# Redistributing the delta/du preparation and its high/low split over the Vector, Scalar and Pool engines inside the state-scan loop

A Trainium2 kernel in raw Bass, reviewed for correctness before it was run.

## The reference

~~~python
import numpy as np
import jax
import jax.numpy as jnp
def _softmax(x, axis=-1):
    return jax.nn.softmax(x, axis=axis)
def _gelu(x):
    return jax.nn.gelu(x, approximate=True)
def _silu(x):
    return jax.nn.silu(x)
def _sigmoid(x):
    return jax.nn.sigmoid(x)
def _layernorm(x, axis=-1, eps=1e-05):
    m = jnp.mean(x, axis=axis, keepdims=True)
    v = jnp.var(x, axis=axis, keepdims=True)
    return (x - m) / jnp.sqrt(v + eps)
def _scatter_add(tgt, idx, src, axis=0):
    return tgt.at[idx].add(src)
def _segment_sum(src, seg, n):
    return jax.ops.segment_sum(src, seg, n)
kernel_name = 'mk_flamingo_gated_d1_seqx_r8_a998d9'
def setup_inputs(seed: int=0):
    np.random.seed(seed)
    _w = jnp.asarray
    def _rec_inputs():
        import jax
        import jax.numpy as jnp
        _rk = jax.random.key(seed)
        x = 4.136e-05 + 0.9999 * jax.random.normal(jax.random.fold_in(_rk, 1), (4, 256, 256), jnp.float32)
        _lenS = 256 - jax.random.randint(jax.random.fold_in(_rk, 7), (4,), 0, max(1, 256 // 4) + 1, jnp.int32)
        _lenS2 = 256 - jax.random.randint(jax.random.fold_in(_rk, 8), (4,), 0, max(1, 256 // 4) + 1, jnp.int32)
        _ctx_1024P = jax.random.normal(jax.random.fold_in(_rk, 11), (4, 16, 128), jnp.float32)
        _ctx_1024c = jax.random.dirichlet(jax.random.fold_in(_rk, 511), 0.3 * jnp.ones((16,), jnp.float32), (4, 256))
        _ctx_1024t = jnp.einsum('bsk,bkd->bsd', _ctx_1024c, _ctx_1024P)
        _ctx_1024t = _ctx_1024t * jax.lax.rsqrt(jnp.mean(jnp.square(_ctx_1024t)) + 1e-12) * 0.953939
        ctx_1024 = -0.000292821 + 1.00034 * (_ctx_1024t + 0.3 * jax.random.normal(jax.random.fold_in(_rk, 611), (4, 256, 128), jnp.float32))
        _g = jax.random.normal(jax.random.fold_in(_rk, 9001), (2, 1), jnp.float32)
        _g = jnp.sign(_g) * jnp.maximum(jnp.abs(_g), 1.0) + (_g == 0) * 1.0
        g_xattn = _g[0]
        g_ffn = _g[1]
        return (x, ctx_1024, g_xattn, g_ffn)
    x, ctx_1024, g_xattn, g_ffn = _rec_inputs()
    def _L0_xattn_setup():
        import jax, jax.numpy as jnp
        import numpy as np
        import math
        B, L, DM = (2, 256, 128)
        DS, DC, EXP = (16, 4, 2)
        DI = EXP * DM
        DR = math.ceil(DM / 16)
        DT_MIN, DT_MAX, DT_FLOOR = (0.001, 0.1, 0.0001)
        def _ssm_forward(hidden_states, z, in_proj_w, conv_w, conv_b, x_proj_w, dt_proj_w, dt_proj_b, A_log, D):
            b = hidden_states.shape[0]
            x = jnp.einsum('ed,bld->bel', in_proj_w, hidden_states)
            xp = jnp.pad(x, ((0, 0), (0, 0), (DC - 1, 0)))
            xc = jax.lax.conv_general_dilated(xp, conv_w[:, None, :], window_strides=(1,), padding='VALID', dimension_numbers=('NCH', 'OIH', 'NCH'), feature_group_count=DI)
            u = jax.nn.silu(xc + conv_b[None, :, None])
            x_dbl = jnp.einsum('ke,bel->bkl', x_proj_w, u)
            dt_lo = x_dbl[:, :DR]
            Bm = x_dbl[:, DR:DR + DS]
            Cm = x_dbl[:, DR + DS:]
            delta = jax.nn.softplus(jnp.einsum('er,brl->bel', dt_proj_w, dt_lo) + dt_proj_b[None, :, None])
            A = -jnp.exp(A_log)
            def step(state, xs):
                d_t, B_t, C_t, u_t = xs
                dA = jnp.exp(d_t[..., None] * A)
                state = state * dA + (d_t * u_t)[..., None] * B_t[:, None, :]
                y_t = jnp.einsum('ben,bn->be', state, C_t)
                return (state, y_t)
            xs = (jnp.moveaxis(delta, -1, 0), jnp.moveaxis(Bm, -1, 0), jnp.moveaxis(Cm, -1, 0), jnp.moveaxis(u, -1, 0))
            state0 = jnp.zeros((b, DI, DS), delta.dtype)
            _, ys = jax.lax.scan(step, state0, xs)
            y = jnp.moveaxis(ys, 0, -1)
            y = y + D[None, :, None] * u
            y = y * jax.nn.silu(z)
            return jnp.swapaxes(y, 1, 2)
        key = jax.random.key(seed)
        ks = jax.random.split(key, 8)
        hidden_states = jax.random.normal(ks[0], (B, L, DM), jnp.float32)
        z = jax.random.normal(ks[1], (B, DI, L), jnp.float32)
        in_proj_w = jax.random.normal(ks[2], (DI, DM), jnp.float32) * DM ** (-0.5)
        conv_w = jax.random.normal(ks[3], (DI, DC), jnp.float32) * DC ** (-0.5)
        conv_b = jnp.zeros((DI,), jnp.float32)
        x_proj_w = jax.random.normal(ks[4], (DR + 2 * DS, DI), jnp.float32) * DI ** (-0.5)
        dt_std = DR ** (-0.5)
        dt_proj_w = jax.random.uniform(ks[5], (DI, DR), jnp.float32, -dt_std, dt_std)
        dt = jnp.exp(jax.random.uniform(ks[6], (DI,), jnp.float32) * (math.log(DT_MAX) - math.log(DT_MIN)) + math.log(DT_MIN))
        dt = jnp.clip(dt, DT_FLOOR)
        dt_proj_b = dt + jnp.log(-jnp.expm1(-dt))
        A_log = jnp.log(jnp.broadcast_to(jnp.arange(1, DS + 1, dtype=jnp.float32), (DI, DS)))
        D = jnp.ones((DI,), jnp.float32)
        return dict(hidden_states=hidden_states, z=z, in_proj_w=in_proj_w, conv_w=conv_w, conv_b=conv_b, x_proj_w=x_proj_w, dt_proj_w=dt_proj_w, dt_proj_b=dt_proj_b, A_log=A_log, D=D)
    _L0_xattn_all = _L0_xattn_setup()
    _L0_xattn_in = {k: v for k, v in _L0_xattn_all.items() if k in ('in_proj_w', 'conv_w', 'conv_b', 'x_proj_w', 'dt_proj_w', 'dt_proj_b', 'A_log', 'D')}
    del _L0_xattn_all
    def _L0_ffn_setup():
        import jax, jax.numpy as jnp
        import numpy as np
        B, S, D, M, E, K = (4, 256, 256, 512, 8, 2)
        def _routed_moe(x, gate_w, w0, w1, wo):
            T = x.shape[0]
            logits = jnp.einsum('td,de->te', x, gate_w)
            top_logits, top_idx = jax.lax.top_k(logits, K)
            top_w = jax.nn.softmax(top_logits, axis=-1)
            cw = jnp.zeros((T, E), dtype=x.dtype).at[jnp.arange(T)[:, None], top_idx].add(top_w)
            out = jnp.zeros_like(x)
            for e in range(E):
                h = jax.nn.silu(x @ w0[e]) * (x @ w1[e])
                out = out + cw[:, e:e + 1] * (h @ wo[e])
            return out
        key = jax.random.key(seed)
        ks = jax.random.split(key, 5)
        inputs = jax.random.normal(ks[0], (B, S, D), dtype=jnp.float32)
        gate_w = jax.random.normal(ks[1], (D, E), dtype=jnp.float32) * D ** (-0.5)
        w0 = jax.random.normal(ks[2], (E, D, M), dtype=jnp.float32) * D ** (-0.5)
        w1 = jax.random.normal(ks[3], (E, D, M), dtype=jnp.float32) * D ** (-0.5)
        wo = jax.random.normal(ks[4], (E, M, D), dtype=jnp.float32) * M ** (-0.5)
        decoder_segment_ids = jax.random.randint(jax.random.fold_in(key, 1), (B, S), 0, 2).astype(jnp.int32)
        decoder_positions = jnp.tile(jnp.arange(S, dtype=jnp.int32)[None, :], (B, 1))
        return {'inputs': inputs, 'gate_w': gate_w, 'w0': w0, 'w1': w1, 'wo': wo, 'decoder_segment_ids': decoder_segment_ids, 'decoder_positions': decoder_positions}
    _L0_ffn_all = _L0_ffn_setup()
    _L0_ffn_in = {k: v for k, v in _L0_ffn_all.items() if k in ('gate_w', 'w0', 'w1', 'wo', 'decoder_segment_ids', 'decoder_positions')}
    del _L0_ffn_all
    return {'x': x, 'ctx_1024': ctx_1024, 'g_xattn': g_xattn, 'g_ffn': g_ffn, 'L0_xattn_in_proj_w': _L0_xattn_in['in_proj_w'], 'L0_xattn_conv_w': _L0_xattn_in['conv_w'], 'L0_xattn_conv_b': _L0_xattn_in['conv_b'], 'L0_xattn_x_proj_w': _L0_xattn_in['x_proj_w'], 'L0_xattn_dt_proj_w': _L0_xattn_in['dt_proj_w'], 'L0_xattn_dt_proj_b': _L0_xattn_in['dt_proj_b'], 'L0_xattn_A_log': _L0_xattn_in['A_log'], 'L0_xattn_D': _L0_xattn_in['D'], 'L0_ffn_gate_w': _L0_ffn_in['gate_w'], 'L0_ffn_w0': _L0_ffn_in['w0'], 'L0_ffn_w1': _L0_ffn_in['w1'], 'L0_ffn_wo': _L0_ffn_in['wo'], 'L0_ffn_decoder_segment_ids': _L0_ffn_in['decoder_segment_ids'], 'L0_ffn_decoder_positions': _L0_ffn_in['decoder_positions']}
def reference(x, ctx_1024, g_xattn, g_ffn, L0_xattn_in_proj_w, L0_xattn_conv_w, L0_xattn_conv_b, L0_xattn_x_proj_w, L0_xattn_dt_proj_w, L0_xattn_dt_proj_b, L0_xattn_A_log, L0_xattn_D, L0_ffn_gate_w, L0_ffn_w0, L0_ffn_w1, L0_ffn_wo, L0_ffn_decoder_segment_ids, L0_ffn_decoder_positions):
    import jax
    import jax.numpy as jnp
    def _L0_xattn_ref(hidden_states, z, in_proj_w, conv_w, conv_b, x_proj_w, dt_proj_w, dt_proj_b, A_log, D):
        import jax, jax.numpy as jnp
        import numpy as np
        import math
        B, L, DM = (2, 256, 128)
        DS, DC, EXP = (16, 4, 2)
        DI = EXP * DM
        DR = math.ceil(DM / 16)
        DT_MIN, DT_MAX, DT_FLOOR = (0.001, 0.1, 0.0001)
        def _ssm_forward(hidden_states, z, in_proj_w, conv_w, conv_b, x_proj_w, dt_proj_w, dt_proj_b, A_log, D):
            b = hidden_states.shape[0]
            x = jnp.einsum('ed,bld->bel', in_proj_w, hidden_states)
            xp = jnp.pad(x, ((0, 0), (0, 0), (DC - 1, 0)))
            xc = jax.lax.conv_general_dilated(xp, conv_w[:, None, :], window_strides=(1,), padding='VALID', dimension_numbers=('NCH', 'OIH', 'NCH'), feature_group_count=DI)
            u = jax.nn.silu(xc + conv_b[None, :, None])
            x_dbl = jnp.einsum('ke,bel->bkl', x_proj_w, u)
            dt_lo = x_dbl[:, :DR]
            Bm = x_dbl[:, DR:DR + DS]
            Cm = x_dbl[:, DR + DS:]
            delta = jax.nn.softplus(jnp.einsum('er,brl->bel', dt_proj_w, dt_lo) + dt_proj_b[None, :, None])
            A = -jnp.exp(A_log)
            def step(state, xs):
                d_t, B_t, C_t, u_t = xs
                dA = jnp.exp(d_t[..., None] * A)
                state = state * dA + (d_t * u_t)[..., None] * B_t[:, None, :]
                y_t = jnp.einsum('ben,bn->be', state, C_t)
                return (state, y_t)
            xs = (jnp.moveaxis(delta, -1, 0), jnp.moveaxis(Bm, -1, 0), jnp.moveaxis(Cm, -1, 0), jnp.moveaxis(u, -1, 0))
            state0 = jnp.zeros((b, DI, DS), delta.dtype)
            _, ys = jax.lax.scan(step, state0, xs)
            y = jnp.moveaxis(ys, 0, -1)
            y = y + D[None, :, None] * u
            y = y * jax.nn.silu(z)
            return jnp.swapaxes(y, 1, 2)
        return _ssm_forward(hidden_states, z, in_proj_w, conv_w, conv_b, x_proj_w, dt_proj_w, dt_proj_b, A_log, D)
    def _L0_ffn_ref(inputs, gate_w, w0, w1, wo, decoder_segment_ids, decoder_positions):
        import jax, jax.numpy as jnp
        import numpy as np
        B, S, D, M, E, K = (4, 256, 256, 512, 8, 2)
        def _routed_moe(x, gate_w, w0, w1, wo):
            T = x.shape[0]
            logits = jnp.einsum('td,de->te', x, gate_w)
            top_logits, top_idx = jax.lax.top_k(logits, K)
            top_w = jax.nn.softmax(top_logits, axis=-1)
            cw = jnp.zeros((T, E), dtype=x.dtype).at[jnp.arange(T)[:, None], top_idx].add(top_w)
            out = jnp.zeros_like(x)
            for e in range(E):
                h = jax.nn.silu(x @ w0[e]) * (x @ w1[e])
                out = out + cw[:, e:e + 1] * (h @ wo[e])
            return out
        b, s, d = inputs.shape
        x = inputs.reshape(b * s, d)
        out = _routed_moe(x, gate_w, w0, w1, wo)
        return out.reshape(b, s, d)
    x = x + jnp.tanh(g_xattn[0]) * _L0_xattn_ref(ctx_1024, _layernorm(x, axis=-1), L0_xattn_in_proj_w, L0_xattn_conv_w, L0_xattn_conv_b, L0_xattn_x_proj_w, L0_xattn_dt_proj_w, L0_xattn_dt_proj_b, L0_xattn_A_log, L0_xattn_D)
    x = x + jnp.tanh(g_ffn[0]) * _L0_ffn_ref(_layernorm(x, axis=-1), L0_ffn_gate_w, L0_ffn_w0, L0_ffn_w1, L0_ffn_wo, L0_ffn_decoder_segment_ids, L0_ffn_decoder_positions)
    return x
_drawn_inputs = setup_inputs
def setup_inputs(seed=0):
    import zlib
    import numpy as np
    out = dict(_drawn_inputs(seed))
    spreads = {'L0_xattn_conv_b': (0.0, 0.1), 'L0_xattn_D': (1.0, 0.2)}
    factors = {}
    for name, (base, spread) in spreads.items():
        noise = np.random.default_rng([zlib.crc32(name.encode()), seed]).standard_normal(out[name].shape)
        drawn = base * np.exp(spread * noise) if base else spread * noise
        out[name] = jnp.asarray(drawn.astype(out[name].dtype))
    for name, factor in factors.items():
        out[name] = (out[name] * factor).astype(out[name].dtype)
    return out
~~~

## The kernel before

This version passed the check below.

Parts that the change does not touch are left out, as marked.

~~~python
from contextlib import ExitStack
import numpy as np
import concourse.bass as bass
from concourse import mybir
F32 = mybir.dt.float32
F32R = mybir.dt.float32r
I32 = mybir.dt.int32
U32 = mybir.dt.uint32
ALU = mybir.AluOpType
ACT = mybir.ActivationFunctionType
AX_X = mybir.AxisListType.X
P = 128
B, L, DX = 4, 256, 256
DM, DI, DS, DC, DR = 128, 256, 16, 4, 8
E, MH, TOPK = 8, 512, 2
TOK = B * L
NBLK = TOK // P
NQ = 2
QB = B // NQ
QT = QB * L
QBLK = QT // P
CH = P // DS
GRP = 64
NG = DI // GRP
TPG = GRP // CH
TPH = 2 * TPG
SLOTS = (TOK * TOPK - E) // P + E
EPS = 1e-5
PE_POST = (5, 14, 3, 7, 11)
GATE_AT = (20, 36, 52)
RESIDUAL_AT, NORM_AT, XNT_AT, LGT_AT, BEST_AT, PLACE_AT = 40, 46, 50, 54, 58, 62
ROOT_AT = 42
LEAD = 4
ACT_UPPER = [(2 * (c - 2) * 2 + m // 2 * 2 + 2, c, m) for c in (2, 3) for m in range(4)]
POOL_LOWER = [(4, (2, 0)), (8, (2, 2)), (16, (3, 0)), (20, (3, 2))]
DVE_LOWER = [[(6, (2, 1)), (12, (2, 3)), (16, (3, 1))], [(24, (3, 3))]]
AHEAD = 2
RING = 4
def build(nc, x, ctx_1024, g_xattn, g_ffn, in_proj_w, conv_w, conv_b, x_proj_w, dt_proj_w, dt_proj_b,
          A_log, D, gate_w, w0, w1, wo, out):
    stack = ExitStack()
    with stack:
        def sb(name, shape, dt=F32):
            return stack.enter_context(nc.sbuf_tensor(name, shape, dt))
        def sem(name):
            return stack.enter_context(nc.semaphore(name))
        W0 = sb("W0", [P, E, 2, MH])
        W1 = sb("W1", [P, E, 2, MH])
        WO = sb("WO", [P, E, 4, DX])
        early = WO[:, :, :, :].rearrange("p e k n -> p (e k n)")
        taken = [0]
        def early_part(n):
            taken[0] += n
            return early[:, taken[0] - n:taken[0]]
        ctx_sb = early_part(NBLK * DM).rearrange("p (t d) -> p t d", t=NBLK)
        ctxT = early_part(B * (L + DC - 1)).rearrange("p (b l) -> p b l", b=B)
        tapw = early_part(2 * DC * DM).rearrange("p (h k d) -> p h k d", h=2, k=DC)
        tapwT = early_part(2 * DC * P).rearrange("p (h k e) -> p h k e", h=2, k=DC)
        sp_relu, sp_ln, sp_rest = ([early_part(QT) for h in range(2)] for _ in range(3))
        flat = lambda t: t.rearrange("p a b -> p (a b)")
        for terms, buf in ((sp_relu, flat(ctx_sb)), (sp_ln, tapw.rearrange("p h k d -> p (h k d)")), (sp_rest, flat(ctxT))):
            terms += [buf[:, h * QT:(h + 1) * QT] for h in range(2)]
# ... lines 63 to 69 left out
        dA = sb("dA", [P, 2, QT])
        states = sb("states", [P, RING, QT])
        early_two, late_two = states[:, 0:2, :], states[:, 2:4, :]
        hC = sb("hC", [P, 2, QT])
        u = sb("u", [P, NQ, 2, QT])
        xs = sb("xs", [P, NBLK, DX])
        zs = sb("zs", [P, NBLK, DX])
        spread = sb("spread", [P, TPG, P], F32R)
        sum16 = sb("sum16", [P, TPH, P])
        ident = sb("ident", [P, P])
        ones = sb("ones", [P, P])
        before = sb("before", [P, P])
        Aneg = sb("Aneg", [P, NQ * NG * TPG])
        Aexp = sb("Aexp", [P, NG * TPG])
        Alog_sb = sb("Alog_sb", [NG * TPG, P])
        zero = sb("zero", [P, DX])
        xproj_sb = zero[0:DR + 2 * DS, :]
        xprojT_B = sb("xprojT_B", [P, 2, CH, DS])
        xprojT_C = sb("xprojT_C", [P, 2, CH, DS])
        xprojT_dt = sb("xprojT_dt", [P, 2, DR])
        dtw_sb = sb("dtw_sb", [P, 2, DR])
        dtwT = sb("dtwT", [DR, 2, P])
        convw = sb("convw", [P, 2, DC])
        cols = sb("cols", [P, 3, 2])
        vec_rows = sb("vec_rows", [6, P])
        gates = sb("gates", [P, 2])
        tg = sb("tg", [P, 2])
        stats = sb("stats", [P, 2, NBLK, 6])
        mv = sb("mv", [P, 2, NBLK, 2])
        vare = sb("vare", [P, 2, NBLK])
        std = sb("std", [P, 2, NBLK])
        rstd = sb("rstd", [P, 2, NBLK])
        nmr = sb("nmr", [P, NBLK])
        gate_sb = sb("gate_sb", [P, 2, E])
        xnT = sb("xnT", [P, 2, QT])
        lg = sb("lg", [P, QT])
        lgT = lg[0:E, :]
        skip = lg
        ended, begun = (lg[:, k * SLOTS * E:(k + 1) * SLOTS * E].rearrange("p (s e) -> p s e", e=E) for k in range(2))
        logits = sb("logits", [P, NBLK, E])
        top = sb("top", [P, NBLK, 8])
        topi = sb("topi", [P, NBLK, 8], U32)
        topf = sb("topf", [P, NBLK, TOPK])
        iota_e = sb("iota_e", [P, QBLK, E])
        region = sb("region", [P, QBLK, E])
        hot = sb("hot", [P, NQ, TOPK, QBLK, E])
        mask = sb("mask", [P, NQ, QBLK, E])
        rank = sb("rank", [P, NQ, QBLK, E])
# ... lines 118 to 151 left out
        PD = [stack.enter_context(nc.psum_tensor(f"PD{i}", [P, 512], F32)) for i in range(2)]
        PU = [stack.enter_context(nc.psum_tensor(f"PU{i}", [P, 512], F32)) for i in range(2)]
        PY = stack.enter_context(nc.psum_tensor("PY", [P, 2, QT], F32))
        PZ = [stack.enter_context(nc.psum_tensor(f"PZ{i}", [P, 512], F32)) for i in range(2)]
# ... lines 156 to 161 left out
        CONV = [bank[i] for i in (0, 1)]
        XI = [bank[i] for i in (2, 4)]
        DT = [bank[i][0:DR, :] for i in (5, 1)]
        BC = [[bank[6], bank[0]], [bank[5], bank[6]]]
        DRAW = [bank[i] for i in (3, 7, 2, 4)]
        x_slots = nc.dram_tensor("x_slots", [E * TOK, DX], F32, kind="Internal").ap()
        y_slots = nc.dram_tensor("y_slots", [SLOTS * P, DX], F32, kind="Internal").ap()
# ... lines 169 to 174 left out
        taps_ok = [sem("taps_ok0"), sem("taps_ok1")]
        conv_ps, u_ok, dt_ps, dt_ok, bc_ps, draw_ps, abs_ok, relu_ok, sp_exp_ok, sp_ln_ok, one_plus, rest_ok, base_ok = map(
            sem, ("conv_ps", "u_ok", "dt_ps", "dt_ok", "bc_ps", "draw_ps", "abs_ok", "relu_ok", "sp_exp_ok", "sp_ln_ok",
                  "one_plus", "rest_ok", "base_ok"))
        bc_ok = [sem("bc_ok0"), sem("bc_ok1")]
        delta_ok, du_ok, hi_ok, dve_lo = ([sem(f"{n}{c}") for c in range(2 * NQ)] for n in ("delta_ok", "du_ok", "hi_ok", "dve_lo"))
        pool_lo = sem("pool_lo")
        skip_ok, gz_ok, turned_ps = sem("skip_ok"), sem("gz_ok"), sem("turned_ps")
        d_spread, du_spread, exp_done, dbu_done, scan_done, hc_done, y_done = map(
            sem, ("d_spread", "du_spread", "exp_done", "dbu_done", "scan_done", "hc_done", "y_done"))
        zero_ok, zeroed = sem("zero_ok"), sem("zeroed")
        x2_ok, stats2_ok, std2_ok, rstd2_ok, xn_ok, xnT_ps, xnT_ok, lgT_ps, lgT_ok, logit_ps, logit_ok = map(
            sem, ("x2_ok", "stats2_ok", "std2_ok", "rstd2_ok", "xn_ok", "xnT_ps", "xnT_ok", "lgT_ps", "lgT_ok", "logit_ps", "logit_ok"))
        route, mask_ok, rank_ps, rank_out, egap_ok, slots_ok, pos_ok, scattered = map(
            sem, ("route", "mask_ok", "rank_ps", "rank_out", "egap_ok", "slots_ok", "pos_ok", "scattered"))
        table_ok = sem("table_ok")
        gap_ok, cols_ok, ypos_ok = sem("gap_ok"), sem("cols_ok"), sem("ypos_ok")
        x_in = [sem("x_in0"), sem("x_in1")]
# ... lines 193 to 199 left out
        def part_of(c, m):
            k = m % 2
            return (d_parts, du_parts)[m // 2][:, 2 * c + k, :], (delta, du)[m // 2][c], k
        def upper(eng, copy, c, m):
            parts, src, k = part_of(c, m)
            rows = slice(GRP * k, GRP * (k + 1))
            eng.wait_ge((delta_ok, du_ok)[m // 2][c], 1)
            copy(parts[rows, :], src[rows, :]).then_inc(hi_ok[c], 1)
        def lower(eng, c, m, done):
            parts, src, k = part_of(c, m)
            rows, other = slice(GRP * k, GRP * (k + 1)), slice(GRP * (1 - k), GRP * (2 - k))
            eng.wait_ge(hi_ok[c], m + 1)
            eng.tensor_tensor(parts[other, :], src[rows, :], parts[rows, :], ALU.subtract).then_inc(done, 1)
        def delta_and_du(eng, c):
            eng.wait_ge(sp_ln_ok, c + 1)
            eng.wait_ge(base_ok, c + 1)
            eng.tensor_tensor(delta[c], sp_ln[c], sp_rest[c], ALU.add).then_inc(delta_ok[c], 1)
            eng.wait_ge(delta_ok[c], 1)
            eng.tensor_tensor(du[c], delta[c], u[:, c // 2, c % 2, :], ALU.mult).then_inc(du_ok[c], 1)
        @block.sync
        def _(sp):
# ... lines 221 to 230 left out
            for e in range(E):
                sp.dma_start(x_slots[e * TOK:(e + 1) * TOK, :].rearrange("(t p) d -> p t d", p=P),
                             zero[:, :].rearrange("p (o d) -> p o d", o=1).to_broadcast((P, NBLK, DX))).then_inc(zeroed, 16)
            sp.wait_ge(pool_lo, 2 * 2 * NQ)
            for c in range(2 * NQ):
                sp.wait_ge(dve_lo[c], 2)
            for e in range(E):
                sp.dma_start(WO[:, e, :, :], wo[e].rearrange("(k p) n -> p k n", p=P)).then_inc(ld["w"], 16)
# ... lines 239 to 256 left out
        def _(pool):
# ... lines 258 to 265 left out
                                   pattern=[[-CH, TPG], [-1, CH], [0, DS]], channel_multiplier=1).then_inc(consts, 1)
                pool.wait_ge(consts, 4 + part)
            pool.memset(sum16[:, :, :], 1.0).then_inc(consts, 1)
            pool.memset(ones[:, :], 1.0).then_inc(consts, 1)
            pool.memset(before[:, :], 1.0).then_inc(consts, 1)
            pool.memset(carry[:, :, :], 1.0).then_inc(consts, 1)
            pool.wait_ge(consts, 9)
            pool.affine_select(out=sum16[:, :, :], in_=sum16[:, :, :], compare_op=ALU.is_ge, fill=0.0, base=0,
                               pattern=[[DS * CH, TPH], [-DS, P]], channel_multiplier=1).then_inc(consts, 1)
            pool.affine_select(out=before[:, :], in_=before[:, :], compare_op=ALU.is_gt, fill=0.0, base=0,
                               pattern=[[1, P]], channel_multiplier=-1).then_inc(consts, 1)
            pool.memset(carry[:, :, 0:1], 0.0).then_inc(consts, 1)
            for tab, pattern in ((iota_e, [[0, QBLK], [1, E]]), (region, [[0, QBLK], [TOK, E]]), (iota_k, [[0, E], [P, NBLK]]),
                                 (iota_s, [[1, SLOTS], [0, E]])):
                pool.iota(tab[:, :, :], pattern=pattern, base=0, channel_multiplier=0,
                          allow_small_or_imprecise_dtypes=True).then_inc(consts, 1)
            pool.iota(iota_8e[:, :], pattern=[[NBLK, E]], base=0, channel_multiplier=0,
                      allow_small_or_imprecise_dtypes=True).then_inc(consts, 1)
            pool.wait_ge(consts, 17)
            pool.affine_select(out=sum16[:, :, :], in_=sum16[:, :, :], compare_op=ALU.is_ge, fill=0.0, base=DS - 1,
                               pattern=[[-DS * CH, TPH], [DS, P]], channel_multiplier=-1).then_inc(consts, 1)
            pool.wait_ge(smallT_ps, 1)
            pool.memset(zero[:, :], 0.0).then_inc(zero_ok, 1)
            for c in range(2 * NQ):
                pool.wait_ge(relu_ok, c + 1)
                pool.wait_ge(rest_ok, c + 1)
                pool.tensor_tensor(sp_rest[c], sp_relu[c], sp_rest[c], ALU.subtract).then_inc(base_ok, 1)
            delta_and_du(pool, 1)
            pool.wait_ge(du_ok[1], 1)
            for c in range(2):
                for m in range(2):
                    lower(pool, c, m, pool_lo)
                    pool.wait_ge(pool_lo, 2 * c + m + 1)
            delta_and_du(pool, 2)
            pool.sem_inc(hc_done, RING)
            def times_C(q, at, end):
                pool.wait_ge(bc_ok[q], 2)
                with pool.Fori(0, (end - at) // RING) as t:
                    for i in range(RING):
                        n = RING * t + (at + i)
                        pool.wait_ge(scan_done, n + 1 + AHEAD)
                        pool.wait_ge(y_done, n + 1)
                        pool.tensor_tensor(hC[:, i % 2, :], states[:, i, :], C_rep[:, q, :],
                                           ALU.mult).then_inc(hc_done, 1)
            at = 0
            for k, (after, (c, m)) in enumerate(POOL_LOWER):
                times_C(0, at, after)
                pool.wait_ge(hc_done, RING + after)
                lower(pool, c, m, pool_lo)
                pool.wait_ge(pool_lo, 4 + k + 1)
                at = after
            times_C(0, at, 2 * TPH)
            times_C(1, 2 * TPH, 4 * TPH)
            pool.wait_ge(zeroed, 16 * E)
            for q in range(NQ):
                pool.wait_ge(xn_ok, (q + 1) * QBLK)
                pool.wait_ge(pos_ok, q + 1)
                for k in range(TOPK):
                    for r in range(QBLK):
                        pool.indirect_dma_start(out=x_slots, out_offset=bass.IndirectOffsetOnAxis(ap=pos[:, q, k, r:r + 1], axis=0),
                                                in_=xn[:, q * QBLK + r, :], in_offset=None).then_inc(scattered, 16)
            pool.wait_ge(scattered, 16 * TOPK * NBLK)
            for i in range(2):
                pool.wait_ge(y_out[i], 16 * ((SLOTS + 1 - i) // 2))
            pool.wait_ge(ypos_ok, NQ)
            for i in range(NBLK):
                for k in range(TOPK):
                    pool.indirect_dma_start(out=got[k][:, i, :], out_offset=None, in_=y_slots,
                                            in_offset=bass.IndirectOffsetOnAxis(ap=ypos[:, i // QBLK, k, i % QBLK:i % QBLK + 1],
                                                                                axis=0)).then_inc(gathered[i], 16)
        @block.scalar
        def _(act):
            for v, vec in enumerate((conv_b, dt_proj_b, D)):
                act.dma_start(vec_rows[2 * v:2 * v + 2, :], vec.rearrange("(h p) -> h p", p=P)).then_inc(ld["small"], 16)
            act.dma_start(xproj_sb[:, :], x_proj_w).then_inc(ld["small"], 16)
            act.dma_start(dtw_sb[:, :, :], dt_proj_w.rearrange("(h p) r -> p h r", p=P)).then_inc(ld["small"], 16)
            act.dma_start(Alog_sb[:, :], A_log.rearrange("(j c) n -> j (c n)", c=CH)).then_inc(ld["small"], 16)
            act.dma_start(gate_sb[:, :, :], gate_w.rearrange("(k p) e -> p k e", p=P)).then_inc(ld["small"], 16)
            for i, gv in enumerate((g_xattn, g_ffn)):
                act.dma_start(gates[:, i:i + 1], gv.rearrange("(a n) -> a n", a=1).to_broadcast((P, 1))).then_inc(ld["gates"], 16)
            act.wait_ge(inwT_ps_ok, 1)
            act.activation(inwT, inwT_ps, ACT.Copy).then_inc(inwT_ok, 1)
            for h in range(2):
                act.wait_ge(tapT_ps, h + 1)
                act.activation(tapwT[:, h, :, :].rearrange("p k e -> p (k e)"), bank[6 + h], ACT.Copy).then_inc(tapT_ok, 1)
            act.wait_ge(ld["gates"], 32)
            act.activation(tg[:, :], gates[:, :], ACT.Tanh).then_inc(tanh_ok, 1)
            act.wait_ge(stats_ok, NBLK * 2 + 1)
            act.activation(std[:, 0, :], vare[:, 0, :], ACT.Sqrt).then_inc(std_ok, 1)
            act.wait_ge(cols_ok, 1)
            def silu_u(c):
                q, h = divmod(c, 2)
                if q:
                    act.wait_ge(taps_ok[h], DC)
                else:
                    act.wait_ge(conv_ps, c + 1)
                act.activation(u[:, q, h, :], u[:, q, h, :] if q else CONV[c], ACT.Silu, bias=cols[:, 0, h:h + 1]).then_inc(u_ok, 1)
            def silu_z(i):
                act.activation(zs[:, i, :], xs[:, i, :], ACT.Silu, bias=nmr[:, i:i + 1],
                               scale=rstd[:, 0, i:i + 1]).then_inc(zs_ok, 1)
            act.wait_ge(rstd_ok, 2)
            for i in range(2):
                silu_z(i)
            silu_u(0)
            for i in range(2, 7):
                silu_z(i)
            for c in range(1, 2 * NQ):
                silu_u(c)
            silu_z(7)
            act.wait_ge(Alog_ok, 1)
            act.activation(Aexp[:, :], Aexp[:, :], ACT.Exp).then_inc(Aexp_ok, 1)
            for q in range(NQ):
                for c in (2 * q, 2 * q + 1):
                    act.wait_ge(relu_ok, c + 1)
                    act.activation(sp_exp[c], DRAW[c], ACT.Abs, bias=cols[:, 1, c % 2:c % 2 + 1]).then_inc(abs_ok, 1)
                for c in (2 * q, 2 * q + 1):
                    act.wait_ge(abs_ok, c + 1)
                    act.activation(sp_exp[c], sp_exp[c], ACT.Exp, scale=-1.0).then_inc(sp_exp_ok, 1)
            for c in range(2 * NQ):
                act.wait_ge(sp_exp_ok, c + 1)
                act.activation(sp_ln[c], sp_exp[c], ACT.Ln, bias=1.0).then_inc(sp_ln_ok, 1)
            act_copy = lambda out, in_: act.activation(out, in_, ACT.Copy)
            for n, rep in enumerate((B_rep, C_rep)):
                act.wait_ge(bc_ps, 3 + n)
                act_copy(rep[:, 1, :], BC[1][n]).then_inc(bc_ok[1], 1)
            for m in range(4):
                upper(act, act_copy, 1, m)
            act.wait_ge(Aneg_ok, 2)
            act.sem_inc(exp_done, AHEAD)
            def decay(at, end):
                with act.Fori(at // 2, end // 2) as t:
                    for i in range(2):
                        n = 2 * t + i
                        act.wait_ge(d_spread, n + 1)
                        act.wait_ge(scan_done, n + 1)
                        act.activation(dA[:, i, :].rearrange("p (b l) -> p b l", b=QB)[:, :, 1:L],
                                       PD[i][:, :].rearrange("p (b l) -> p b l", b=QB)[:, :, 1:L],
                                       ACT.Exp, scale=Aneg[:, bass.ds(n, 1)]).then_inc(exp_done, 1)
            def root(q):
                act.wait_ge(stats2_ok, (q + 1) * (2 * QBLK + 1))
                act.activation(std[:, 1, q * QBLK:(q + 1) * QBLK], vare[:, 1, q * QBLK:(q + 1) * QBLK], ACT.Sqrt).then_inc(std2_ok, 1)
            def exp_table():
                act.activation(Aexp[0:1, 0:1], tg[0:1, 0:1], ACT.Exp).then_inc(table_ok, 1)
            exp_table()
            at = 0
            for after, c, m in ACT_UPPER:
                if after > at:
                    decay(at, after)
                    at = after
                upper(act, act_copy, c, m)
            decay(at, ROOT_AT)
            root(0)
            act.wait_ge(table_ok, 1)
            exp_table()
            decay(ROOT_AT, NQ * 2 * TPH)
            root(1)
            act.wait_ge(gap_ok, 1)
            act.activation(egap[:, :], gap[:, :], ACT.Exp).then_inc(egap_ok, 1)
            act.wait_ge(scattered, 16 * TOPK * NBLK)
            def xT_out(s, i):
                act.wait_ge(xT_ps, s + 1)
                if not (isinstance(s, int) and s < 2):
                    act.wait_ge(u_ps, s - 1)
                act.activation(xT_tile[i].rearrange("p k t -> p (k t)"), bank[6][:, i * DX:(i + 1) * DX], ACT.Copy).then_inc(xT_ok, 1)
            def silu(s, i):
                act.wait_ge(g_ps, s + 1)
                if not (isinstance(s, int) and s < 2):
                    act.wait_ge(hid_ok, s - 1)
                act.activation(silu_g[:, i, :], bank[i][:, :], ACT.Silu).then_inc(silu_ok, 1)
            def y_store(s, i, reused):
                act.wait_ge(y_ps, s + 1)
                if reused is not None:
                    act.wait_ge(y_out[i], reused)
                act.activation(y_tile[i], bank[7][:, i * DX:(i + 1) * DX], ACT.Copy).then_inc(y_sb, 1)
# ... lines 440 to 444 left out
            for s in range(2):
                xT_out(s + 2, s)
                silu(s + 1, (s + 1) % 2)
                y_store(s, s, None)
            with act.Fori(1, (SLOTS - 3) // 2) as t:
                for i in range(2):
# ... lines 451 to 460 left out
        def _(pe):
# ... lines 462 to 521 left out
            def sum_states(h, j, n):
                pe.wait_ge(hc_done, n + 1 + RING)
                pe.matmul(PY[:, bass.ds(h, 1), :].rearrange("p o t -> p (o t)"), sum16[:, j, :], hC[:, j % 2, :],
                          start=(j == 0), stop=(j == TPH - 1)).then_inc(y_done, 1)
# ... lines 526 to 570 left out
            pe.wait_ge(consts, 18)
            pe.sem_inc(y_done, AHEAD)
            def parts_of(c):
                pe.wait_ge(hi_ok[c], 4)
                pe.wait_ge(pool_lo, 2 * (c + 1))
                pe.wait_ge(dve_lo[c], 2)
            parts_of(0)
            for j in range(LEAD):
                spread_tile(0, j, j)
            due = TPH - LEAD - 1
            half(0, 0, hooks={due: lambda: parts_of(1)})
            half(0, 1, hooks={due: lambda: (parts_of(2), parts_of(3))})
            half(1, 2, hooks={PE_POST[0]: lambda: turn_gz(0), PE_POST[1]: lambda: turn_xn(0)})
            half(1, 3, last=True, hooks={PE_POST[2]: lambda: router(0), PE_POST[3]: lambda: turn_logits(0),
                                         PE_POST[4]: lambda: ranks(0)})
            turn_gz(1)
            turn_xn(1)
# ... lines 588 to 655 left out
        def _(dve):
# ... lines 657 to 659 left out
            for h in range(2):
                for k in range(DC):
                    dve.tensor_scalar(tapw[:, h, k, :], inw[:, h, :], convw[:, h, k:k + 1], None, ALU.mult).then_inc(tapw_ok, 1)
            for q in range(NQ):
                dve.wait_ge(ctxT_ps, 4 * (q + 1))
# ... lines 665 to 671 left out
            dve.wait_ge(stats_ok, 2 * NBLK)
            dve.tensor_scalar(vare[:, 0, :], mv[:, 0, :, 1], EPS, None, ALU.add).then_inc(stats_ok, 1)
            def tap(h, back):
                q_u = u[:, 1, h, :].rearrange("p (b l) -> p b l", b=QB)
                xi = XI[h].rearrange("p (b l) -> p b l", b=QB)
                w = convw[:, h, DC - 1 - back:DC - back]
                if back == 0:
                    dve.wait_ge(xi_ps, h + 1)
                    dve.tensor_scalar(q_u, xi, w, None, ALU.mult).then_inc(taps_ok[h], 1)
                else:
                    dve.wait_ge(taps_ok[h], back)
                    dve.scalar_tensor_tensor(out=q_u[:, :, back:], in0=xi[:, :, 0:L - back], scalar=w, in1=q_u[:, :, back:],
# ... lines 684 to 698 left out
            dve.tensor_copy(dtwT[:, :, :].rearrange("r h e -> r (h e)"), bank[3][0:DR, P:3 * P]).then_inc(small_ok, 1)
            dve.tensor_copy(Aexp[:, :], A_ps).then_inc(Alog_ok, 1)
            for back in range(1, DC):
                for h in range(2):
# ... lines 703 to 714 left out
            def rounding(q):
                for c in (2 * q, 2 * q + 1):
                    dve.wait_ge(sp_exp_ok, c + 1)
                    dve.tensor_scalar(sp_rest[c], sp_exp[c], 1.0, None, ALU.add).then_inc(one_plus, 1)
                for c in (2 * q, 2 * q + 1):
                    dve.wait_ge(one_plus, c + 1)
                    dve.scalar_tensor_tensor(out=sp_rest[c], in0=sp_rest[c], scalar=1.0, in1=sp_exp[c],
                                             op0=ALU.subtract, op1=ALU.subtract).then_inc(rest_ok, 1)
            dt_out(0)
            dt_out(1)
            relu(0)
            relu(1)
            dve.wait_ge(Aexp_ok, 1)
            for k in range(NQ):
                dve.tensor_scalar(Aneg[:, k * NG * TPG:(k + 1) * NG * TPG], Aexp[:, :], -1.0, None, ALU.mult).then_inc(Aneg_ok, 1)
            relu(2)
            relu(3)
            rounding(0)
            bc_out(0)
            rounding(1)
            delta_and_du(dve, 0)
            for m in range(4):
                upper(dve, dve.tensor_copy, 0, m)
            bc_out(1)
            for c in range(2):
                for m in range(2, 4):
                    lower(dve, c, m, dve_lo[c])
            delta_and_du(dve, 3)
            dve.wait_ge(sp_ln_ok, 4)
            dve.wait_ge(rest_ok, 4)
            dve.memset(dA[:, :, :].rearrange("p i (b l) -> p (i b) l", b=QB)[:, :, 0:1], 0.0).then_inc(scan_done, AHEAD)
            def drive(q, j, n):
                dve.wait_ge(du_spread, n + 1)
                dve.wait_ge(hc_done, n + 1)
                dve.tensor_tensor(states[:, j, :], PU[j % 2][:, :], B_rep[:, q, :], ALU.mult).then_inc(dbu_done, 1)
            def scan(j, n):
                dve.wait_ge(exp_done, n + 1 + AHEAD)
                dve.wait_ge(dbu_done, n + 1 + AHEAD)
                dve.tensor_tensor_scan(states[:, j, :], dA[:, j % 2, :], states[:, j, :], 0.0,
                                       ALU.mult, ALU.add).then_inc(scan_done, 1)
            def drive_and_scan(q, j, n):
                if q < NQ:
                    drive(q, (j + 1) % RING, n + 1)
                scan(j, n)
            def tiles_to(q, at, end):
                last = (q + 1) * 2 * TPH - 1
                turns = (min(end, last) - at) // RING
                if turns:
                    with dve.Fori(0, turns) as t:
                        for i in range(RING):
                            drive_and_scan(q, (at + i) % RING, RING * t + (at + i))
                for n in range(at + RING * turns, end):
                    drive_and_scan(q + (n == last), n % RING, n)
                return end
            def run(q, at, *work):
                for after, do in work:
                    at = tiles_to(q, at, after)
                    do()
                tiles_to(q, at, (q + 1) * 2 * TPH)
            def gated(q, h, it):
                dve.wait_ge(y_done, AHEAD + (it + 1) * TPH)
                if it:
# ... lines 777 to 784 left out
            def residual(q):
                for r in range(QB):
                    b = q * QB + r
                    dve.wait_ge(turned_ps, b + 1)
                    xb = xs[:, 2 * b:2 * b + 2, :].rearrange("p t d -> p (t d)")
                    dve.scalar_tensor_tensor(out=xb, in0=PZ[r][:, :], scalar=tg[:, 0:1], in1=xb,
                                             op0=ALU.mult, op1=ALU.add).then_inc(x2_ok, 1)
                base = q * (2 * QBLK + 1)
# ... lines 793 to 799 left out
                cut = slice(q * QBLK, (q + 1) * QBLK)
                dve.tensor_scalar(vare[:, 1, cut], mv[:, 1, cut, 1], EPS, None, ALU.add).then_inc(stats2_ok, 1)
            def normed(q):
                cut = slice(q * QBLK, (q + 1) * QBLK)
# ... lines 804 to 858 left out
                dve.tensor_copy(dest[:, q, :, :], pos_f[:, q, :, :]).then_inc(done, 1)
            def places(q):
                dve.wait_ge(rank_ps, q + 1)
                dve.wait_ge(consts, 18)
                sums = blocksum[:, q, :, :]
                dve.tensor_copy(rank[:, q, :, :].rearrange("p t e -> p (t e)"), PZ[0][:, 0:QBLK * E]).then_inc(rank_out, 1)
                dve.wait_ge(rank_out, 2 * q + 1)
                dve.tensor_copy(sums, PZ[0][:, 64:64 + QBLK * E].rearrange("p (t e) -> p e t", e=E)).then_inc(rank_out, 1)
                dve.wait_ge(rank_out, 2 * q + 2)
                link(dve.tensor_tensor_scan(upto[:, q, :, :].rearrange("p e t -> p (e t)"), carry[:, :, :].rearrange("p e t -> p (e t)"),
                                            sums.rearrange("p e t -> p (e t)"), 0.0, ALU.mult, ALU.add))
                if q == 0:
                    link(dve.tensor_copy(count[:, 0, :], upto[:, 0, :, QBLK - 1]))
                else:
                    link(dve.tensor_tensor(count[:, 1, :], upto[:, 1, :, QBLK - 1], count[:, 0, :], ALU.add))
                link(dve.tensor_tensor(upto[:, q, :, :], upto[:, q, :, :], sums, ALU.subtract))
                link(dve.tensor_tensor(rank[:, q, :, :], rank[:, q, :, :], upto[:, q, :, :].rearrange("p e t -> p t e"), ALU.add))
                if q:
                    link(dve.tensor_tensor(rank[:, q, :, :], rank[:, q, :, :],
                                           count[:, 0, :].rearrange("p (o e) -> p o e", o=1).to_broadcast((P, QBLK, E)), ALU.add))
                rows_of(q, region[:, :, :], pos, pos_ok)
            dve.sem_inc(dbu_done, AHEAD)
            drive(0, 0, 0)
            run(0, 0, *[(after, lambda c=c, m=m: lower(dve, c, m, dve_lo[c])) for after, (c, m) in DVE_LOWER[0]],
                (GATE_AT[0], lambda: gated(0, 0, 0)),
                *[(after, lambda c=c, m=m: lower(dve, c, m, dve_lo[c])) for after, (c, m) in DVE_LOWER[1]])
            run(1, 2 * TPH, (GATE_AT[1], lambda: gated(0, 1, 1)), (RESIDUAL_AT, lambda: residual(0)), (NORM_AT, lambda: normed(0)),
                (XNT_AT, lambda: xnT_out(0)), (GATE_AT[2], lambda: gated(1, 0, 2)), (LGT_AT, lambda: lgT_out(0)),
                (BEST_AT, lambda: best_two(0)), (PLACE_AT, lambda: places(0)))
            gated(1, 1, 3)
            residual(1)
            normed(1)
            xnT_out(1)
            lgT_out(1)
            best_two(1)
            places(1)
            dve.tensor_tensor(gap[:, :], top[:, :, 1], top[:, :, 0], ALU.subtract).then_inc(gap_ok, 1)
            cnt = count[:, 1, :].rearrange("p (e o) -> p e o", o=1).to_broadcast((P, E, NBLK))
            link(dve.tensor_tensor(over[:, :, :], cnt, iota_k[:, :, :], ALU.is_gt))
            link(dve.tensor_reduce(tiles[:, :], over[:, :, :], AX_X, ALU.add))
            link(dve.tensor_tensor_scan(tile_end[:, :], ones[:, 0:E], tiles[:, :], 0.0, ALU.mult, ALU.add))
            link(dve.tensor_tensor(first_slot[:, :], tile_end[:, :], tiles[:, :], ALU.subtract))
            per_slot = lambda v: v[:, :].rearrange("p (o e) -> p o e", o=1).to_broadcast((P, SLOTS, E))
            link(dve.tensor_tensor(ended[:, :, :], iota_s[:, :, :], per_slot(tile_end), ALU.is_ge))
            link(dve.tensor_tensor(begun[:, :, :], iota_s[:, :, :], per_slot(first_slot), ALU.is_ge))
            link(dve.tensor_reduce(slot_f[:, 0, :], ended[:, :, :], AX_X, ALU.add))
            link(dve.tensor_tensor(row_shift[:, :], iota_8e[:, :], first_slot[:, :], ALU.subtract))
            link(dve.tensor_tensor(begun[:, :, :], begun[:, :, :], ended[:, :, :], ALU.subtract))
            link(dve.tensor_tensor(begun[:, :, :], begun[:, :, :], per_slot(row_shift), ALU.mult))
            link(dve.tensor_reduce(slot_f[:, 1, :], begun[:, :, :], AX_X, ALU.add))
            link(dve.tensor_tensor(slot_f[:, 1, :], slot_f[:, 1, :], iota_s[:, :, 0], ALU.add))
            link(dve.tensor_scalar(slot_f[:, 0, :], slot_f[:, 0, :], float(E - 1), None, ALU.min))
            dve.tensor_copy(slot_tab[:, :, :], slot_f[:, :, :]).then_inc(slots_ok, 1)
            link(dve.tensor_scalar(first_row[:, :], first_slot[:, :], float(P), None, ALU.mult))
            for q in range(NQ):
                dve.wait_ge(pos_ok, q + 1)
                rows_of(q, first_row[:, :].rearrange("p (o e) -> p o e", o=1).to_broadcast((P, QBLK, E)), ypos, ypos_ok)
            dve.wait_ge(egap_ok, 1)
            link(dve.tensor_scalar(eden[:, :], egap[:, :], 1.0, None, ALU.add))
            link(dve.reciprocal(eden[:, :], eden[:, :]))
            link(dve.tensor_scalar(wts[:, 0, :], eden[:, :], tg[:, 1:2], None, ALU.mult))
            link(dve.tensor_tensor(wts[:, 1, :], wts[:, 0, :], egap[:, :], ALU.mult))
            def hidden(s, i, used):
                dve.wait_ge(silu_ok, s + 1)
                dve.wait_ge(u_ps, s + 1)
                if used is not None:
                    dve.wait_ge(hidT_ps, used)
                dve.tensor_tensor(hid[:, i, :], bank[2 + i][:, :], silu_g[:, i, :], ALU.mult).then_inc(hid_ok, 1)
            def turned(s, i, used):
                dve.wait_ge(hidT_ps, s + 1)
                if used is not None:
                    dve.wait_ge(y_ps, used)
                dve.tensor_copy(hidT[:, i, :], bank[4 + i][:, :]).then_inc(hidT_ok, 1)
            for s in range(2):
                hidden(s, s, None)
                turned(s, s, None)
            with dve.Fori(1, (SLOTS - 1) // 2) as t:
                for i in range(2):
# ... lines 937 to 947 left out
INPUTS = ("x", "ctx_1024", "g_xattn", "g_ffn", "L0_xattn_in_proj_w", "L0_xattn_conv_w", "L0_xattn_conv_b",
          "L0_xattn_x_proj_w", "L0_xattn_dt_proj_w", "L0_xattn_dt_proj_b", "L0_xattn_A_log", "L0_xattn_D",
          "L0_ffn_gate_w", "L0_ffn_w0", "L0_ffn_w1", "L0_ffn_wo")
def kernel(**inputs):
# ... lines 952 to 955 left out
    for name in INPUTS:
        a = np.ascontiguousarray(inputs[name])
        arrays["in_" + name] = a
        args.append(nc.dram_tensor("in_" + name, a.shape, mybir.dt.from_np(a.dtype), kind="ExternalInput").ap())
    out = nc.dram_tensor("out", (B, L, DX), F32, kind="ExternalOutput").ap()
# ... lines 961 to 964 left out
~~~

## The change

The change shortens the stretch before the selective-scan loop. Only chunk 0's split, plus chunk 1's `delta` and `du`, is prepared up front. The rest of chunk 1, and all of chunks 2 and 3, are prepared between tiles of the running loop by tables of tile counts (`ACT_UPPER`, `POOL_LOWER`, `DVE_SPLIT`). Pool gives up computing `delta` and `du`, releases the state ring earlier, and the exp table is warmed sooner through a private scratch cell.

~~~diff
--- before.py
+++ after.py
@@ -30,11 +30,11 @@
 GATE_AT = (20, 36, 52)
 RESIDUAL_AT, NORM_AT, XNT_AT, LGT_AT, BEST_AT, PLACE_AT = 40, 46, 50, 54, 58, 62
 ROOT_AT = 42
 LEAD = 4
-ACT_UPPER = [(2 * (c - 2) * 2 + m // 2 * 2 + 2, c, m) for c in (2, 3) for m in range(4)]
-POOL_LOWER = [(4, (2, 0)), (8, (2, 2)), (16, (3, 0)), (20, (3, 2))]
-DVE_LOWER = [[(6, (2, 1)), (12, (2, 3)), (16, (3, 1))], [(24, (3, 3))]]
+ACT_UPPER = [(2, 1, 0), (2, 1, 1), (4, 1, 2), (4, 1, 3)] + [(8 * c - 8 + 2 * m, c, m) for c in (2, 3) for m in range(4)]
+POOL_LOWER = [(4, (1, 0)), (8, (1, 1)), (12, (2, 0)), (16, (2, 1)), (20, (3, 0)), (24, (3, 1))]
+DVE_SPLIT = [(3, 1, 2), (6, 1, 3), (9, 2, None), (13, 3, None), (18, 2, 2), (20, 2, 3), (23, 3, 2), (25, 3, 3)]
 AHEAD = 2
 RING = 4
 def build(nc, x, ctx_1024, g_xattn, g_ffn, in_proj_w, conv_w, conv_b, x_proj_w, dt_proj_w, dt_proj_b,
           A_log, D, gate_w, w0, w1, wo, out):
@@ -90,8 +90,9 @@
         dtw_sb = sb("dtw_sb", [P, 2, DR])
         dtwT = sb("dtwT", [DR, 2, P])
         convw = sb("convw", [P, 2, DC])
         cols = sb("cols", [P, 3, 2])
+        scratch = sb("scratch", [1, 1])
         vec_rows = sb("vec_rows", [6, P])
         gates = sb("gates", [P, 2])
         tg = sb("tg", [P, 2])
         stats = sb("stats", [P, 2, NBLK, 6])
@@ -285,20 +286,17 @@
             pool.affine_select(out=sum16[:, :, :], in_=sum16[:, :, :], compare_op=ALU.is_ge, fill=0.0, base=DS - 1,
                                pattern=[[-DS * CH, TPH], [DS, P]], channel_multiplier=-1).then_inc(consts, 1)
             pool.wait_ge(smallT_ps, 1)
             pool.memset(zero[:, :], 0.0).then_inc(zero_ok, 1)
+            pool.sem_inc(hc_done, RING)
             for c in range(2 * NQ):
                 pool.wait_ge(relu_ok, c + 1)
                 pool.wait_ge(rest_ok, c + 1)
                 pool.tensor_tensor(sp_rest[c], sp_relu[c], sp_rest[c], ALU.subtract).then_inc(base_ok, 1)
-            delta_and_du(pool, 1)
-            pool.wait_ge(du_ok[1], 1)
-            for c in range(2):
-                for m in range(2):
-                    lower(pool, c, m, pool_lo)
-                    pool.wait_ge(pool_lo, 2 * c + m + 1)
-            delta_and_du(pool, 2)
-            pool.sem_inc(hc_done, RING)
+            pool.wait_ge(base_ok, 2 * NQ)
+            for m in range(2):
+                lower(pool, 0, m, pool_lo)
+                pool.wait_ge(pool_lo, m + 1)
             def times_C(q, at, end):
                 pool.wait_ge(bc_ok[q], 2)
                 with pool.Fori(0, (end - at) // RING) as t:
                     for i in range(RING):
@@ -311,9 +309,9 @@
             for k, (after, (c, m)) in enumerate(POOL_LOWER):
                 times_C(0, at, after)
                 pool.wait_ge(hc_done, RING + after)
                 lower(pool, c, m, pool_lo)
-                pool.wait_ge(pool_lo, 4 + k + 1)
+                pool.wait_ge(pool_lo, 2 + k + 1)
                 at = after
             times_C(0, at, 2 * TPH)
             times_C(1, 2 * TPH, 4 * TPH)
             pool.wait_ge(zeroed, 16 * E)
@@ -352,8 +350,10 @@
             act.activation(tg[:, :], gates[:, :], ACT.Tanh).then_inc(tanh_ok, 1)
             act.wait_ge(stats_ok, NBLK * 2 + 1)
             act.activation(std[:, 0, :], vare[:, 0, :], ACT.Sqrt).then_inc(std_ok, 1)
             act.wait_ge(cols_ok, 1)
+            def exp_table():
+                act.activation(scratch[:, :], tg[0:1, 0:1], ACT.Exp).then_inc(table_ok, 1)
             def silu_u(c):
                 q, h = divmod(c, 2)
                 if q:
                     act.wait_ge(taps_ok[h], DC)
@@ -383,14 +383,13 @@
                     act.activation(sp_exp[c], sp_exp[c], ACT.Exp, scale=-1.0).then_inc(sp_exp_ok, 1)
             for c in range(2 * NQ):
                 act.wait_ge(sp_exp_ok, c + 1)
                 act.activation(sp_ln[c], sp_exp[c], ACT.Ln, bias=1.0).then_inc(sp_ln_ok, 1)
+            exp_table()
             act_copy = lambda out, in_: act.activation(out, in_, ACT.Copy)
             for n, rep in enumerate((B_rep, C_rep)):
                 act.wait_ge(bc_ps, 3 + n)
                 act_copy(rep[:, 1, :], BC[1][n]).then_inc(bc_ok[1], 1)
-            for m in range(4):
-                upper(act, act_copy, 1, m)
             act.wait_ge(Aneg_ok, 2)
             act.sem_inc(exp_done, AHEAD)
             def decay(at, end):
                 with act.Fori(at // 2, end // 2) as t:
@@ -403,11 +402,8 @@
                                        ACT.Exp, scale=Aneg[:, bass.ds(n, 1)]).then_inc(exp_done, 1)
             def root(q):
                 act.wait_ge(stats2_ok, (q + 1) * (2 * QBLK + 1))
                 act.activation(std[:, 1, q * QBLK:(q + 1) * QBLK], vare[:, 1, q * QBLK:(q + 1) * QBLK], ACT.Sqrt).then_inc(std2_ok, 1)
-            def exp_table():
-                act.activation(Aexp[0:1, 0:1], tg[0:1, 0:1], ACT.Exp).then_inc(table_ok, 1)
-            exp_table()
             at = 0
             for after, c, m in ACT_UPPER:
                 if after > at:
                     decay(at, after)
@@ -735,12 +731,11 @@
             delta_and_du(dve, 0)
             for m in range(4):
                 upper(dve, dve.tensor_copy, 0, m)
             bc_out(1)
-            for c in range(2):
-                for m in range(2, 4):
-                    lower(dve, c, m, dve_lo[c])
-            delta_and_du(dve, 3)
+            for m in range(2, 4):
+                lower(dve, 0, m, dve_lo[0])
+            delta_and_du(dve, 1)
             dve.wait_ge(sp_ln_ok, 4)
             dve.wait_ge(rest_ok, 4)
             dve.memset(dA[:, :, :].rearrange("p i (b l) -> p (i b) l", b=QB)[:, :, 0:1], 0.0).then_inc(scan_done, AHEAD)
             def drive(q, j, n):
@@ -878,11 +873,11 @@
                                            count[:, 0, :].rearrange("p (o e) -> p o e", o=1).to_broadcast((P, QBLK, E)), ALU.add))
                 rows_of(q, region[:, :, :], pos, pos_ok)
             dve.sem_inc(dbu_done, AHEAD)
             drive(0, 0, 0)
-            run(0, 0, *[(after, lambda c=c, m=m: lower(dve, c, m, dve_lo[c])) for after, (c, m) in DVE_LOWER[0]],
-                (GATE_AT[0], lambda: gated(0, 0, 0)),
-                *[(after, lambda c=c, m=m: lower(dve, c, m, dve_lo[c])) for after, (c, m) in DVE_LOWER[1]])
+            split_c = [(after, lambda c=c, m=m: delta_and_du(dve, c) if m is None else lower(dve, c, m, dve_lo[c]))
+                       for after, c, m in DVE_SPLIT]
+            run(0, 0, *sorted([*split_c, (GATE_AT[0], lambda: gated(0, 0, 0))], key=lambda w: w[0]))
             run(1, 2 * TPH, (GATE_AT[1], lambda: gated(0, 1, 1)), (RESIDUAL_AT, lambda: residual(0)), (NORM_AT, lambda: normed(0)),
                 (XNT_AT, lambda: xnT_out(0)), (GATE_AT[2], lambda: gated(1, 0, 2)), (LGT_AT, lambda: lgT_out(0)),
                 (BEST_AT, lambda: best_two(0)), (PLACE_AT, lambda: places(0)))
             gated(1, 1, 3)
~~~

## The check

The check is the build for the chip, then a run in the instruction-level simulator with its race detector on. The run must end, and the outputs must be finite and agree with the reference within bounds. The ways it can end:

A. it passes
B. a data race: two accesses to the same memory (SBUF, PSUM or DRAM) that nothing orders, a PSUM bank conflict among them
C. a semaphore race: a wait that different increments can meet, or an increment or clear that is not ordered with a wait and can change what the wait sees
D. deadlock or hang: instructions wait on each other for ever, whether the build finds the cycle, the simulator stops, or the run times out
E. NaN or inf turns up in an output or on the way
F. wrong values: finite, but they differ from the reference by more than the check allows
G. a read of memory that was never written or still holds another tile's data, or an access out of bounds
H. the build refuses the kernel: no space, an operand or instruction that the hardware rules do not allow, or a check of the builder such as low-precision accumulation
I. the chip stops the program with an error

## The review, before the run

With `TPH = 16`, one `q` has 32 tiles and chunk `c` owns tiles 16c to 16c+15. The riskiest part is the three tables, because each entry places a cross-engine wait inside a loop whose engines already feed one another tile by tile.

**Per-tile handshake.** ACT starts with `act.sem_inc(exp_done, AHEAD)`, and each `decay` adds 1. DVE's `scan(j, n)` waits `exp_done >= n + 1 + AHEAD`, so scan n needs decay n. In return, `decay` n waits `scan_done >= n + 1`, so it needs scans up to n-2.

**Chunk 1.**
- `delta_and_du(dve, 1)` runs before the loop, so the ACT uppers after 2 and 4 tiles find `delta_ok[1]` and `du_ok[1]` set.
- `lower(dve, 1, 2)` after 3 tiles needs `hi_ok[1] >= 3`, which ACT gives after decay 3. Decay 3 needs only scans 0 and 1.
- `lower(dve, 1, 3)` after 6 tiles is safe as well.
- Pool's `(4, (1, 0))` and `(8, (1, 1))` bring `pool_lo` to 4. This comes before PE's `parts_of(1)` hook at tile 11 needs it.

**Chunk 2, the least trusted place.** The ACT entries are `(8 * c - 8 + 2 * m, c, m)`, which for c=2 gives 8, 10, 12 and 14. ACT runs decays 0..7 and then calls `upper(act, act_copy, 2, 0)`, which waits `delta_ok[2] >= 1`.

The only remaining producer is DVE, since `delta_and_du(pool, 2)` was removed. Its entry is `(9, 2, None)`, so `tiles_to(0, 6, 9)` must finish before `delta_and_du(dve, 2)` runs. That call scans tiles 6, 7 and 8.

- `scan(0, 8)` waits `exp_done >= 8 + 1 + 2 = 11`.
- After decays 0..7, `exp_done` is 2 + 8 = 10. Decay 8 sits behind ACT's wait in ACT's in-order stream.
- ACT therefore waits for DVE's `delta_ok[2]`, and DVE waits for ACT's eleventh `exp_done`.

No other visible line increments either semaphore. Pool then stalls at n=8 on `scan_done >= 11` (it stands at 10), and PE stalls behind both. In the old code this could not happen, because Pool made chunk 2 and DVE chunk 3 before the loop. An ACT count of at least 9, so 10 with its two-tile steps, or a DVE count of at most 8, would break the cycle.

**Chunk 3.** DVE computes it after 13 tiles and ACT wants it after 16, which is the right order. The lowers after 23 and 25 follow the uppers at 20 and 22. PE needs all of chunks 2 and 3 at tile 27.

**Checked and found safe:**
- Pool's part counts: two lowers per chunk in order 0, 1, 2, 3 match `pool_lo >= 2 * (c + 1)`. The intermediate waits `2 + k + 1` match too.
- Every Pool boundary is a multiple of `RING` and every ACT boundary is even. The slots `states[:, i, :]`, `hC[:, i % 2, :]` and `PD[i]` therefore still line up.
- DVE's odd boundaries are handled by `(at + i) % RING` and the remainder loop.
- `hi_ok[c]` order: for each chunk one engine does m = 0..3 in order.
- The early `pool.sem_inc(hc_done, RING)` keeps the same totals. DVE still waits `sp_ln_ok` 4 and `rest_ok` 4 before the first write of `dA` or `states`.
- The WO load still waits `pool_lo` 8 and `dve_lo[c]` 2. Those come after all split work that reads the early area.
- `scratch` is written only by ACT, with `table_ok >= 1` waited between the two writes, and nothing reads it.
- `split_c` binds `c` and `m` as lambda defaults, and the sort key is only the count, so `None` is never compared.
- The arithmetic of the split is unchanged, so there is no new numerical risk.

The storage behind `delta`, `du` and the part buffers lies in omitted lines, which leaves a small chance of a race being reported first.

Chances: A 3%, B 3%, C 1%, D 90%, E 0.5%, F 1%, G 0.5%, H 0.5%, I 0.5%.

Forecast: D

## The result

The version deadlocked.

~~~text
DeadlockException: Deadlock detected!
simulate(): machine quiescent with 41 timeline(s) still parked — deadlock:
  core 0 I-1129: parked on DeviceAcquire { device: Engine { engine: PE, component: WAIT_STAGE }, role: OTHER, parts: DeviceParts { mask: 65535, mode: 0 } }
  core 0 I-1129: parked on SemWait { wait: SyncWait { sync_type: semaphore, id: 166, ant_name: Some("exp_done"), wait_mode: sem_ge_imm, wait_value: Some(11), wait_reg: None }, receive_overhead_ns: 29 }
  core 0 I-1131: parked on DeviceAcquire { device: Engine { engine: PE, component: WAIT_STAGE }, role: OTHER, parts: DeviceParts { mask: 65535, mode: 0 } }
  core 0 I-1133: parked on DeviceAcquire { device: Engine { engine: PE, component: WAIT_STAGE }, role: OTHER, parts: DeviceParts { mask: 65535, mode: 0 } }
  core 0 I-1135: parked on DeviceAcquire { device: Engine { engine: PE, component: WAIT_STAGE }, role: OTHER, parts: DeviceParts { mask: 65535, mode: 0 } }
  core 0 I-1137: parked on DeviceAcquire { device: Engine { engine: PE, component: WAIT_STAGE }, role: OTHER, parts: DeviceParts { mask: 65535, mode: 0 } }
  core 0 I-1139: parked on DeviceAcquire { device: Engine { engine: PE, component: WAIT_STAGE }, role: OTHER, parts: DeviceParts { mask: 65535, mode: 0 } }
  core 0 I-1141: parked on DeviceAcquire { device: Engine { engine: PE, component: WAIT_STAGE }, role: OTHER, parts: DeviceParts { mask: 65535, mode: 0 } }
  core 0 I-1143: parked on DeviceAcquire { device: Engine { engine: PE, component: WAIT_STAGE }, role: OTHER, parts: DeviceParts { mask: 65535, mode: 0 } }
  core 0 I-1155: parked on DeviceAcquire { device: Engine { engine: PE, component: ISSUE_QUEUE }, role: OTHER, parts: DeviceParts { mask: 65535, mode: 0 } }
  core 0 I-2313: parked on SemWait { wait: SyncWait { sync_type: semaphore, id: 166, ant_name: Some("exp_done"), wait_mode: sem_ge_imm, wait_value: Some(11), wait_reg: None }, receive_overhead_ns: 11 }
  core 0 I-331: parked on SemWait { wait: SyncWait { sync_type: semaphore, id: 168, ant_name: Some("scan_done"), wait_mode: sem_ge_imm, wait_v
~~~

## The repair

A later version passed the same check. Against the failing version:

~~~diff
--- before.py
+++ after.py
@@ -25,19 +25,19 @@
 TPG = GRP // CH
 TPH = 2 * TPG
 SLOTS = (TOK * TOPK - E) // P + E
 EPS = 1e-5
 PE_POST = (5, 14, 3, 7, 11)
 GATE_AT = (20, 36, 52)
 RESIDUAL_AT, NORM_AT, XNT_AT, LGT_AT, BEST_AT, PLACE_AT = 40, 46, 50, 54, 58, 62
 ROOT_AT = 42
 LEAD = 4
-ACT_UPPER = [(2, 1, 0), (2, 1, 1), (4, 1, 2), (4, 1, 3)] + [(8 * c - 8 + 2 * m, c, m) for c in (2, 3) for m in range(4)]
+ACT_UPPER = [(2, 1, 0), (2, 1, 1), (4, 1, 2), (4, 1, 3)] + [(4 * c + 4 + m // 2 * 2, c, m) for c in (2, 3) for m in range(4)]
 POOL_LOWER = [(4, (1, 0)), (8, (1, 1)), (12, (2, 0)), (16, (2, 1)), (20, (3, 0)), (24, (3, 1))]
 DVE_SPLIT = [(3, 1, 2), (6, 1, 3), (9, 2, None), (13, 3, None), (18, 2, 2), (20, 2, 3), (23, 3, 2), (25, 3, 3)]
 AHEAD = 2
 RING = 4
 def build(nc, x, ctx_1024, g_xattn, g_ffn, in_proj_w, conv_w, conv_b, x_proj_w, dt_proj_w, dt_proj_b,
           A_log, D, gate_w, w0, w1, wo, out):
     stack = ExitStack()
     with stack:
         def sb(name, shape, dt=F32):
~~~

## Why

**The lines.** Three parts of the change form the cycle:
- The new `ACT_UPPER` entry `(8 * c - 8 + 2 * m, c, m)` gives 8, 10, 12 and 14 for c=2.
- The new `DVE_SPLIT` has `(9, 2, None)`.
- `delta_and_du(pool, 2)` was removed, so that DVE entry is the only printed producer of `delta_ok[2]`.

**Code order on ACT.** ACT runs decays 0 to 7, then `upper(act, act_copy, 2, 0)`, then decay 8. The upper begins with a wait for `delta_ok[2] >= 1`.

**Code order on DVE.** After the entry `(6, 1, 3)`, DVE runs tiles 6, 7 and 8, and only then `delta_and_du(dve, 2)`. For `tiles_to(0, 6, 9)`, `turns` is (9 - 6) // 4 = 0. The three tiles are therefore emitted by the plain Python loop.

**The arithmetic.**
- `scan` waits for `exp_done >= n + 1 + AHEAD`, which at tile 8 is 11.
- ACT has added 2 by `sem_inc` and 8 by decays 0 to 7, which makes 10.
- The eleventh increment belongs to decay 8, which stands behind ACT's upper.
- That upper waits for DVE's `delta_ok[2]`, which stands behind scan 8. Neither engine can move.

Decay 7 itself is reachable. It needs `scan_done >= 8`, which is 2 from the memset plus scans 0 to 5.

**The tool text.** I-2313 is parked on `exp_done` with `wait_value: Some(11)`, the value computed for scan 8. Its engine is not printed.

I-1129 waits for the same value and also carries a PE device entry. The PE line with that wait is left out above. It is consistent with PE holding back a write to one of the two `PD` banks until decay 8 has read it. If so, PE is a follower and not part of the cycle.

I-331 is parked on `scan_done`, and the output breaks off before its value. Pool's wait at n=8 would be 11 against a count of 10.

**Why the old version ran.** Pool made chunk 2's `delta` and `du`, and DVE made chunk 3's, before the loop. ACT's uppers for those chunks never waited on anything behind a scan.

**The repair.** Only `ACT_UPPER` changes. `4 * c + 4 + m // 2 * 2` gives 12, 12, 14, 14 for chunk 2 and 16, 16, 18, 18 for chunk 3.
- Decays 0 to 11 now come before the first chunk-2 upper. Scan 8 gets its 11, and `delta_and_du(dve, 2)` runs.
- Decay 11 needs `scan_done >= 12`, so scans 0 to 9. Scan 9 follows `delta_and_du(dve, 2)`, which by then waits on nothing from ACT's upper.
- The later consumers still fit. Pool's lower of `(2, 0)` after 12 tiles needs `hi_ok[2] >= 1`, and DVE's lower after 18 needs 3.

This cures the fault, because ACT now runs decay 8 before the first chunk-2 upper; no wait is weakened. The chunk-2 values do the work. Chunk 3 still starts at 16, after DVE's 13, and its closer spacing was not needed for this cycle. `scratch`, the moved `exp_table()`, the earlier `hc_done` increment and the changed `pool_lo` count have nothing to do with it.

By the same counts, a first chunk-2 upper at 10, or a DVE count of 8, would also break the cycle (not run).

**Not settled.** The printed part of the message stops before any wait on `delta_ok2`, so ACT's place is derived from the code. It also does not show PE's position by line.

## On a chip

Yes, the kernel would hang: two in-order instruction streams each wait for a semaphore increment that stands behind the other's wait, and nothing else printed supplies either. This rests on the code and on the Trainium skill's page "Debugging Trainium Hangs", which lists unsatisfiable semaphore waits as a cause of hangs; no chip run is shown.

## The review in hindsight

The review was right in letter and cause. The deciding step was to expand the table formula to "8, 10, 12 and 14" and set the first value against DVE's `(9, 2, None)`. It then counted `exp_done` as "2 + 8 = 10" against the 11 that `scan(0, 8)` needs. The tool's `wait_value: Some(11)` on `exp_done` is that number.

It also noted that removing `delta_and_du(pool, 2)` left DVE as the only producer, which closed the other way out. Its proposed bound, an ACT count of at least 9 and so 10 in two-tile steps, agrees with the direction of the repair, which uses 12.

One point stayed general: "PE stalls behind both". The run shows an instruction with a PE entry parked on `exp_done` 11 as well, but the PE lines that hold that wait are left out above, so the review could not have named it.

## What to carry to other kernels

When side work is placed at tile counts inside a loop shared by several engines, compare the counts of producer and consumer across engines. The consumer's count must be late enough that it has already released every tile the producer must pass first, with the run-ahead included in the sum.

When preparation moves from before a loop into it, recheck every wait on its result. A wait that nothing inside the loop could hold up before can become half of a cycle. Expand table formulas into numbers, because the counts 8 and 9 here were enough to stop the kernel.
